# Earlier cut-over for the first expert blocks (14 instead of 10), finer split of the last batch's routing and block-table work, and its new place inside the vector engine's block step

A Trainium2 kernel in raw Bass, reviewed for correctness before it was run.

## The reference

~~~python
import numpy as np
import jax
import jax.numpy as jnp
def _softmax(x, axis=-1):
    return jax.nn.softmax(x, axis=axis)
def _gelu(x):
    return jax.nn.gelu(x, approximate=True)
def _silu(x):
    return jax.nn.silu(x)
def _sigmoid(x):
    return jax.nn.sigmoid(x)
def _layernorm(x, axis=-1, eps=1e-05):
    m = jnp.mean(x, axis=axis, keepdims=True)
    v = jnp.var(x, axis=axis, keepdims=True)
    return (x - m) / jnp.sqrt(v + eps)
def _scatter_add(tgt, idx, src, axis=0):
    return tgt.at[idx].add(src)
def _segment_sum(src, seg, n):
    return jax.ops.segment_sum(src, seg, n)
kernel_name = 'mk_adaln_d1_jaxref_r8_59bf88'
def setup_inputs(seed: int=0):
    np.random.seed(seed)
    _w = jnp.asarray
    def _L0_attn_setup():
        import math
        import jax, jax.numpy as jnp
        import numpy as np
        HEAD_DIM = 128
        NUM_HEADS = 16
        ROPE_BASE = 10000.0
        def _rope_tables(seq_len, dim, dtype):
            inv_freq = 1.0 / ROPE_BASE ** (jnp.arange(0, dim, 2, dtype=jnp.float32) / dim)
            t = jnp.arange(seq_len, dtype=jnp.float32)
            freqs = jnp.einsum('i,j->ij', t, inv_freq)
            emb = jnp.concatenate([freqs, freqs], axis=-1)
            return (jnp.cos(emb).astype(dtype), jnp.sin(emb).astype(dtype))
        def _rotate_half(x):
            x1, x2 = jnp.split(x, 2, axis=-1)
            return jnp.concatenate([-x2, x1], axis=-1)
        def _apply_rope(x, cos, sin):
            return x * cos[None, :, None, :] + _rotate_half(x) * sin[None, :, None, :]
        key = jax.random.key(seed)
        k1, k2, k3 = jax.random.split(key, 3)
        B, S, dim = (2, 256, 256)
        out_dim = (NUM_HEADS + 2 * NUM_HEADS) * HEAD_DIM
        x = jax.random.normal(k1, (B, S, dim), dtype=jnp.float32)
        w_qkv = jax.random.normal(k2, (out_dim, dim), dtype=jnp.float32) * 0.02
        w_out = jax.random.normal(k3, (dim, NUM_HEADS * HEAD_DIM), dtype=jnp.float32) * 0.02
        return {'x': x, 'w_qkv': w_qkv, 'w_out': w_out}
    _L0_attn_in = _L0_attn_setup()
    def _L0_ffn_setup():
        import jax, jax.numpy as jnp
        import numpy as np
        JITTER_EPS = 0.01
        NUM_EXPERTS = 8
        TOP_K = 2
        HIDDEN = 256
        INTER = 512
        def _routing(logits):
            top2_vals, top2_idx = jax.lax.top_k(logits, TOP_K)
            def one_multiplier(thresh, base_scores, sel):
                factor = jnp.maximum(jnp.abs(logits), thresh)
                jitter_mask = (thresh - logits) / factor > 2.0 * JITTER_EPS
                s = jnp.where(jitter_mask, -jnp.inf, base_scores)
                p = jax.nn.softmax(s, axis=-1)
                return jnp.take_along_axis(p, sel[:, None], axis=-1)
            m1 = one_multiplier(top2_vals[:, 0:1], logits, top2_idx[:, 0])
            sel0_onehot = jax.nn.one_hot(top2_idx[:, 0], logits.shape[-1], dtype=bool)
            scores2 = jnp.where(sel0_onehot, -jnp.inf, logits)
            m2 = one_multiplier(top2_vals[:, 1:2], scores2, top2_idx[:, 1])
            multiplier = jnp.concatenate([m1, m2], axis=-1)
            return (multiplier, top2_idx)
        key = jax.random.key(seed)
        ks = jax.random.split(key, 5)
        B, S = (2, 256)
        hidden_states = jax.random.normal(ks[0], (B, S, HIDDEN), dtype=jnp.float32)
        scale_h = 1.0 / np.sqrt(HIDDEN)
        scale_i = 1.0 / np.sqrt(INTER)
        gate_w = jax.random.normal(ks[1], (NUM_EXPERTS, HIDDEN), dtype=jnp.float32) * scale_h
        w1 = jax.random.normal(ks[2], (NUM_EXPERTS, INTER, HIDDEN), dtype=jnp.float32) * scale_h
        w3 = jax.random.normal(ks[3], (NUM_EXPERTS, INTER, HIDDEN), dtype=jnp.float32) * scale_h
        w2 = jax.random.normal(ks[4], (NUM_EXPERTS, HIDDEN, INTER), dtype=jnp.float32) * scale_i
        return {'hidden_states': hidden_states, 'gate_w': gate_w, 'w1': w1, 'w2': w2, 'w3': w3}
    _L0_ffn_in = _L0_ffn_setup()
    _L0_c = _w((lambda *s: np.random.randn(*s).astype(np.float32) * 0.05)(8, 256))
    _L0_wmod = _w((lambda *s: np.random.randn(*s).astype(np.float32) * 0.05)(256, 6 * 256) * 256 ** (-0.5))
    _d = {'L0_attn_x': _L0_attn_in['x'], 'L0_attn_w_qkv': _L0_attn_in['w_qkv'], 'L0_attn_w_out': _L0_attn_in['w_out'], 'L0_ffn_gate_w': _L0_ffn_in['gate_w'], 'L0_ffn_w1': _L0_ffn_in['w1'], 'L0_ffn_w2': _L0_ffn_in['w2'], 'L0_ffn_w3': _L0_ffn_in['w3'], 'L0_c': _L0_c, 'L0_wmod': _L0_wmod}
    _x0 = _d['L0_attn_x']
    _d['L0_attn_x'] = jax.random.normal(jax.random.fold_in(jax.random.key(seed), 1), (8, 256, 256), dtype=_x0.dtype)
    del _x0
    return _d
def reference(L0_attn_x, L0_attn_w_qkv, L0_attn_w_out, L0_ffn_gate_w, L0_ffn_w1, L0_ffn_w2, L0_ffn_w3, L0_c, L0_wmod):
    def _L0_attn_ref(x, w_qkv, w_out):
        import math
        import jax, jax.numpy as jnp
        import numpy as np
        HEAD_DIM = 128
        NUM_HEADS = 16
        ROPE_BASE = 10000.0
        def _rope_tables(seq_len, dim, dtype):
            inv_freq = 1.0 / ROPE_BASE ** (jnp.arange(0, dim, 2, dtype=jnp.float32) / dim)
            t = jnp.arange(seq_len, dtype=jnp.float32)
            freqs = jnp.einsum('i,j->ij', t, inv_freq)
            emb = jnp.concatenate([freqs, freqs], axis=-1)
            return (jnp.cos(emb).astype(dtype), jnp.sin(emb).astype(dtype))
        def _rotate_half(x):
            x1, x2 = jnp.split(x, 2, axis=-1)
            return jnp.concatenate([-x2, x1], axis=-1)
        def _apply_rope(x, cos, sin):
            return x * cos[None, :, None, :] + _rotate_half(x) * sin[None, :, None, :]
        B, S, _ = x.shape
        H, D = (NUM_HEADS, HEAD_DIM)
        qkv = jnp.einsum('bsd,od->bso', x, w_qkv)
        qkv = qkv.reshape(B, S, 3 * H, D)
        q = qkv[:, :, :H, :]
        k = qkv[:, :, H:2 * H, :]
        v = qkv[:, :, 2 * H:, :]
        cos, sin = _rope_tables(S, D, x.dtype)
        q = _apply_rope(q, cos, sin)
        k = _apply_rope(k, cos, sin)
        scale = 1.0 / math.sqrt(D)
        logits = jnp.einsum('bqhd,bkhd->bhqk', q, k) * scale
        attn = jax.nn.softmax(logits.astype(jnp.float32), axis=-1).astype(logits.dtype)
        out = jnp.einsum('bhqk,bkhd->bqhd', attn, v)
        out = out.reshape(B, S, H * D)
        return jnp.einsum('bso,do->bsd', out, w_out)
    def _L0_ffn_ref(hidden_states, gate_w, w1, w2, w3):
        import jax, jax.numpy as jnp
        import numpy as np
        JITTER_EPS = 0.01
        NUM_EXPERTS = 8
        TOP_K = 2
        HIDDEN = 256
        INTER = 512
        def _routing(logits):
            top2_vals, top2_idx = jax.lax.top_k(logits, TOP_K)
            def one_multiplier(thresh, base_scores, sel):
                factor = jnp.maximum(jnp.abs(logits), thresh)
                jitter_mask = (thresh - logits) / factor > 2.0 * JITTER_EPS
                s = jnp.where(jitter_mask, -jnp.inf, base_scores)
                p = jax.nn.softmax(s, axis=-1)
                return jnp.take_along_axis(p, sel[:, None], axis=-1)
            m1 = one_multiplier(top2_vals[:, 0:1], logits, top2_idx[:, 0])
            sel0_onehot = jax.nn.one_hot(top2_idx[:, 0], logits.shape[-1], dtype=bool)
            scores2 = jnp.where(sel0_onehot, -jnp.inf, logits)
            m2 = one_multiplier(top2_vals[:, 1:2], scores2, top2_idx[:, 1])
            multiplier = jnp.concatenate([m1, m2], axis=-1)
            return (multiplier, top2_idx)
        B, S, H = hidden_states.shape
        x = hidden_states.reshape(-1, H)
        logits = jnp.einsum('th,eh->te', x, gate_w)
        multiplier, top2_idx = _routing(logits)
        out = jnp.zeros_like(x)
        for e in range(NUM_EXPERTS):
            w_e = jnp.sum(multiplier * (top2_idx == e), axis=-1)
            h = jax.nn.silu(x @ w1[e].T) * (x @ w3[e].T)
            out = out + w_e[:, None] * (h @ w2[e].T)
        return out.reshape(B, S, H)
    x = L0_attn_x
    mod = (_silu(L0_c) @ L0_wmod).reshape(L0_c.shape[0], 6, 1, -1)
    sa, ca, ga, sb, cb, gb = (mod[:, 0], mod[:, 1], mod[:, 2], mod[:, 3], mod[:, 4], mod[:, 5])
    ga = (2 * (ga >= 0) - 1) * jnp.maximum(jnp.abs(ga), 0.25)
    gb = (2 * (gb >= 0) - 1) * jnp.maximum(jnp.abs(gb), 0.25)
    h = _layernorm(x, axis=-1) * (1 + ca) + sa
    x = x + ga * _L0_attn_ref(h, L0_attn_w_qkv, L0_attn_w_out)
    h = _layernorm(x, axis=-1) * (1 + cb) + sb
    x = x + gb * _L0_ffn_ref(h, L0_ffn_gate_w, L0_ffn_w1, L0_ffn_w2, L0_ffn_w3)
    return x
_drawn_inputs = setup_inputs
def setup_inputs(seed=0):
    import zlib
    import numpy as np
    out = dict(_drawn_inputs(seed))
    spreads = {}
    factors = {'L0_attn_w_qkv': 4.686, 'L0_attn_w_out': 4.424}
    for name, (base, spread) in spreads.items():
        noise = np.random.default_rng([zlib.crc32(name.encode()), seed]).standard_normal(out[name].shape)
        drawn = base * np.exp(spread * noise) if base else spread * noise
        out[name] = jnp.asarray(drawn.astype(out[name].dtype))
    for name, factor in factors.items():
        out[name] = (out[name] * factor).astype(out[name].dtype)
    return out
~~~

## The kernel before

This version passed the check below.

Parts that the change does not touch are left out, as marked.

~~~python
from contextlib import ExitStack
import concourse.bass as bass
from concourse import mybir
F32 = mybir.dt.float32
F16 = mybir.dt.float16
I32 = mybir.dt.int32
ALU = mybir.AluOpType
ACT = mybir.ActivationFunctionType
AX = mybir.AxisListType
P = 128
B, S, D = 8, 256, 256
H, DH = 16, 128
E, F = 8, 512
T = B * S
NT = T // P
TT = S // P
KT = D // P
NMOD = 6
EPS = 1e-5
GATE_FLOOR = 0.25
W_UP = 64.0
V_UP = 16.0
P_UP = 256.0
O_UP = 16.0
PASSES = ((0, 0), (0, 1), (1, 0))
HQ = 4
NG = H // HQ
FT = F // P
FW = 2 * KT * F + FT * D
FPART = FW // NG
NB = 2 * T // P + E - 1
EARLY = 10
assert ((B - 1) * S * 2 - E * (P - 1)) // P >= EARLY
XS = T + P
XW = D + 2
G_UP = 16.0
FAR = 3.0e38
JITTER = 0.02
M16_AT, EXP_AT, ROUTE_OPS, TABLE_OPS = 13, 14, 26, 23
TABLE_AT = {"count": 0, "experts": 14, "first rows": 17}
CHAIN = {"first": 0, "second": 7, "both": 12, "kept": 15, "weights": 17, "rows": 22}
LATE = ["gate", "add", "statistics", "moments", "normalise", "shift", "transpose", "logits",
        "first", "second", "both", "kept", "weights", "rows", "scatter 0", "scatter 1"]
PREP = ["normalise", "transpose", "modulate", "low half"]
BETWEEN = {-2: ["gate", "add", "statistics", "moments"], -1: ["normalise"], 0: ["shift", "transpose"],
           1: ["logits", "first"], 2: ["second", "both"], 3: ["kept", "weights"],
           4: ["rows", "scatter 0"], 5: ["scatter 1", "count", "tails 0"],
           6: ["experts", "first rows", "tails 1"]}
assert [p for k in BETWEEN for p in BETWEEN[k] if p in LATE] == LATE
TABLE_STAGES = ("count", "experts", "first rows")
TABLE = 24 + E * NT + 2 * NB * E + NT + NB
YR = 2 * (T + 1)
WCOLS = H * 3 * KT * DH
WALL = WCOLS + H * D
NCH = 16
CH = WALL // NCH
ORDER = (0, 1, 2, 3, 12, 4, 5, 6, 7, 13, 8, 9, 10, 14, 11, 15)
STAGES = 3
assert len(ORDER) == NCH and WALL - WCOLS == 4 * CH and WCOLS == 12 * CH
def chunks_before(i):
    if i == -HQ:
        return range(1, STAGES)
    n = STAGES + (i + HQ - 1)
    return range(n, n + 1) if n < NCH else ()
def chunks_for(i):
    heads = min(i + 5, H)
    used = set(range(-(-heads * 3 * KT * DH // CH)))
    if i > 0:
        used |= {12 + n for n in range((i - 1) // (CH // D) + 1)}
    return 1 + max(ORDER.index(n) for n in used)
def build(nc, x, c, wmod, rope, wall, gate_w, fw, table, out, mscr, wscr, xrows, yrows):
    with ExitStack() as ctx:
        def sb(name, shape, dt=F32):
            return ctx.enter_context(nc.sbuf_tensor(name, shape, dt))
        def bank(name):
            return ctx.enter_context(nc.psum_tensor(name, [P, 512], F32))
        def sem(name):
            return ctx.enter_context(nc.semaphore(name))
        arena = sb("arena", [P, E * 2 * FW], F16)
        spans = (2 * WCOLS, 2 * B * KT * S, 2 * H * D, 2 * H * S)
        assert sum(spans) == E * 2 * FW
        cuts = [sum(spans[:i]) for i in range(5)]
        qkv16 = arena[:, cuts[0]:cuts[1]].rearrange("p (a n) -> p a n", a=2)
        hT = arena[:, cuts[1]:cuts[2]].rearrange("p (a b k s) -> p a b k s", a=2, b=B, k=KT)
# ... lines 85 to 88 left out
        xs = sb("xs", [P, NT, D])
        stage = sb("stage", [P, 1 + STAGES, CH])
        split16 = sb("split16", [P, 2, FPART], F16)
        rope_sb = sb("rope_sb", [P, 2, TT * 2 * DH])
# ... lines 93 to 204 left out
        tails, tails_zero, tails_zero_too, coding, coded, code_out, held_done = (
            sem(n) for n in ("tails", "tails_zero", "tails_zero_too", "coding", "coded", "code_out", "held_done"))
        yg_in = [sem(f"yg_in{i}") for i in range(B)]
        gb_in, stored = sem("gb_in"), sem("stored")
        fin_first, fin_both, fin_gated, fin_done = (
            sem(n) for n in ("fin_first", "fin_both", "fin_gated", "fin_done"))
        block = ctx.enter_context(nc.Block())
        def batch_steps(n, step, late, prep, first=None):
            for g in range(NG):
                for j in range(HQ):
                    if first:
                        first(g * HQ + j)
                    step(n * H + (g * HQ + j), j, n, g * HQ + j, g)
                    if late:
                        late(n - 1, LATE[g * HQ + j])
                    if prep and g * HQ + j < len(PREP):
                        prep(n + 1, PREP[g * HQ + j])
        def run_heads(step, late, prep, first, eng):
            for piece in PREP:
                prep(0, piece)
            for i in range(-HQ, 0):
                first(i)
                step(i, i % HQ, 0, i, 0)
            batch_steps(0, step, None, prep, first)
            with eng.Fori(1, B - 1) as n:
                batch_steps(n, step, late, prep)
            batch_steps(B - 1, step, late, None)
            late(B - 1, "project")
        def head_out(half, h):
            return oT[:, half, h, :]
        def weights_chunk(half, n):
            if n * CH < WCOLS:
                return qkv16[:, half, n * CH:(n + 1) * CH]
            first = (n * CH - WCOLS) // D
            return wo16[:, half, first:first + CH // D, :].rearrange("p h n -> p (h n)")
        def exists(i, ahead):
            return not isinstance(i, int) or 0 <= i + ahead < B * H
        def at(i, b, h, ahead):
            if isinstance(i, int):
                return divmod(i + ahead, H)
            if h + ahead < H:
                return b, h + ahead
            return b + 1, h + ahead - H
        def wait(eng, s, value):
            if not (isinstance(value, int) and value <= 0):
                eng.wait_ge(s, value)
        def all_blocks(step, late, eng):
            for k in range(-2, 8):
                step(k, k % 2, (k - k % 2) // 2, k % 4)
                for piece in BETWEEN.get(k, ()):
                    late(B - 1, piece)
            with eng.Fori(2, (NB - 4) // 4) as r:
                for j in range(4):
                    step(r * 4 + j, j % 2, r * 2 + j // 2, j)
            for k in range((NB - 4) // 4 * 4, NB):
                step(k, k % 2, k // 2, k % 4)
        def has(k, ahead):
            return not isinstance(k, int) or 0 <= k + ahead < NB
        def zero_tails(eng, first):
            eng.wait_ge(tails, 1)
            for e in (first, first + 1):
                row = eng.value_load(free_i[0:1, e:e + 1], min_val=e * XS, max_val=e * XS + T)
                eng.dma_start(xrows[bass.ds(row, P), :], zeros[:, :]) \
                    .then_inc(tails_zero if e < E // 2 else tails_zero_too, 16)
        @block.sync
        def _(sp):
            xt = x.rearrange("(t p) n -> p t n", p=P)
            sp.dma_start(xs[:, 0:TT, :], xt[:, 0:TT, :]).then_inc(x_in, 16)
            def chunk_in(n):
                if n >= STAGES:
                    sp.wait_ge(w_lo, n + 1 - STAGES)
                sp.dma_start(stage[:, 1 + n % STAGES, :], wall[:, ORDER[n] * CH:(ORDER[n] + 1) * CH]) \
                    .then_inc(w_in[n % STAGES], 16)
            for n in range(STAGES):
# ... lines 279 to 281 left out
            chunk_in(STAGES + 1)
            sp.dma_start(stage[:, 0, 0:FPART], fw[0, :, 0:FPART]).then_inc(fw_in, 16)
            for n in range(STAGES + 2, 13):
                chunk_in(n)
# ... lines 286 to 290 left out
            def part_out(b, g):
                sp.wait_ge(fw_lo, b * NG + (g + 1))
                dst = wscr[b, :, :, g * FPART:(g + 1) * FPART] if isinstance(b, int) else \
                    wscr[bass.ds(b, 1), :, :, g * FPART:(g + 1) * FPART].squeeze(0)
                sp.dma_start(dst, split16[:, :, :]).then_inc(fw_out, 16)
            def part_in(b, g):
                src = fw[b, :, g * FPART:(g + 1) * FPART] if isinstance(b, int) else \
                    fw[bass.ds(b, 1), :, g * FPART:(g + 1) * FPART].squeeze(0)
                sp.dma_start(stage[:, 0, 0:FPART], src).then_inc(fw_in, 16)
            def next_part(b, g):
                part_out(b, g)
# ... lines 302 to 332 left out
            for j in range(2):
                sp.wait_ge(y_st[j], 16 * ((NB + 1 - j) // 2))
            results = yrows[0:YR].rearrange("(q r) n -> r q n", q=2)
            def fetch(b):
# ... lines 337 to 347 left out
        def _(pool):
# ... lines 349 to 352 left out
            pool.memset(ones16[:, :], 1.0).then_inc(consts, 1)
            pool.dma_start(table_sb[:, :], table).then_inc(scattered, 16)
            pool.wait_ge(consts, 5)
            pool.affine_select(out=ident[:, :], in_=ident[:, :], compare_op=ALU.not_equal, fill=1.0,
# ... lines 357 to 374 left out
            def step(i, j, b, h, g):
# ... lines 376 to 384 left out
                if exists(i, 2):
                    e = ex[:, (j + 2) % 2, :, :]
                    pool.wait_ge(rsummed, i + 3)
                    pool.tensor_tensor(e, e, rsum[:, (j + 2) % 2, :].unsqueeze(2).to_broadcast([P, TT, S]),
                                       ALU.mult).then_inc(normed, 1)
            def late(b, piece):
                if piece == "moments":
                    pool.wait_ge(l2_mv, (b + 1) * (TT + 1))
                    pool.tensor_tensor(rstd[:, 0:TT], mv[:, 0:TT, 1], half_neg[:, 0:TT], ALU.pow) \
                        .then_inc(l2_rstd, 1)
                if piece == "normalise":
                    pool.wait_ge(scattered, b * 64 + 16)
                    pool.wait_ge(l2_z, (b + 1) * TT)
                    pool.wait_ge(m_in, (b + 1) * 16)
                    pool.tensor_tensor(h2[:, :, 0:D], z[:, :, :], mB[:, 2:3, :].to_broadcast([P, TT, D]),
                                       ALU.mult).then_inc(h2_done, 1)
                if piece == "shift":
                    pool.wait_ge(h2_done, b * 2 + 1)
                    pool.tensor_tensor(h2[:, :, 0:D], h2[:, :, 0:D], mB[:, 3:4, :].to_broadcast([P, TT, D]),
                                       ALU.add).then_inc(h2_done, 1)
                if piece in ("tails 0", "tails 1"):
                    zero_tails(pool, 4 + 2 * int(piece[-1]))
# ... lines 407 to 409 left out
                if piece in ("scatter 0", "scatter 1"):
                    q = int(piece[-1])
                    for t in range(TT):
                        pool.indirect_dma_start(
                            xrows, bass.IndirectOffsetOnAxis(ap=slot_i[:, q, t:t + 1], axis=0),
                            h2[:, t, :], None).then_inc(scattered, 16)
            run_heads(step, late, prep, first, pool)
            def put(k, j, r, part):
                if has(k, 0):
# ... lines 419 to 423 left out
                    pool.indirect_dma_start(
                        yrows, bass.IndirectOffsetOnAxis(ap=code_i[:, j:j + 1], axis=0),
                        y_sb[:, j, :], None).then_inc(y_st[j], 16)
            all_blocks(put, late, pool)
            for b in range(B):
# ... lines 429 to 434 left out
        def _(act):
# ... lines 436 to 464 left out
            def step(i, j, b, h, g):
# ... lines 466 to 478 left out
                if exists(i, 0):
                    act.wait_ge(pv_mm, i + 1)
                    act.activation(head_out(0, h), b_pv[:, 0:S], ACT.Copy,
                                   scale=O_UP / (P_UP * V_UP)).then_inc(o_hi, 1)
                if isinstance(i, int) and i < H:
                    chunks(chunks_before(i + 1))
                if j == 0 and exists(i, -1):
                    part_high(b * NG + g - 1)
                if exists(i, 1):
# ... lines 488 to 491 left out
                if exists(i, 2):
# ... lines 493 to 496 left out
                    for t in range(TT):
                        e = act.activation(ex[:, k, t, :], b_s[:, t * S:(t + 1) * S], ACT.Exp,
                                           bias=nmax[:, k, t:t + 1], accum_out=esum[:, k, t:t + 1])
                    e.then_inc(exped, 1)
            def late(b, piece):
                if piece == "project":
                    part_high(B * NG - 1)
                if piece == "transpose":
                    act.wait_ge(h2_t, b + 1)
                    act.activation(h2T[:, :, :], b_ln[:, :].rearrange("p (k s) -> p k s", k=KT), ACT.Copy) \
                        .then_inc(h2_copy, 1)
                if piece in ("tails 0", "tails 1"):
                    zero_tails(act, 2 * int(piece[-1]))
                if piece == "kept":
                    act.wait_ge(rt, b * ROUTE_OPS + EXP_AT)
                    act.activation(ediff[:, :, :, :], diff[:, :, :, :], ACT.Exp).then_inc(rt_exp, 1)
            run_heads(step, late, prep, first, act)
            act.wait_ge(btab_done, 1)
            act.wait_ge(scattered, (B - 1) * 64 + 16)
            def get(k, slot):
                start = act.value_load(btab[0:1, 1, bass.ds(k, 1)], min_val=0, max_val=E * XS - P)
                act.dma_start(xg[:, slot, :], xrows[bass.ds(start, P), :]).then_inc(xg_in[slot], 16)
            get(0, 0)
            get(1, 1)
            def ffn(k, j, r, part):
                if has(k, 2):
                    act.wait_ge(xt_mm, k + 3)
                    wait(act, b_mm, k + 1)
                    act.activation(xT[:, j, 0, :, :], b_t[:, 0:D].rearrange("p (k s) -> p k s", k=KT),
                                   ACT.Copy).then_inc(x_hi, 1)
                if has(k, 4) and not (isinstance(k, int) and EARLY - 4 <= k < EARLY - 2):
                    act.wait_ge(coded, k + 3)
                    get(k + 4, j)
                if has(k, 0):
                    act.wait_ge(gt_mm, k + 1)
                    wait(act, y_mm, k)
                    act.activation(gT[:, 0, :, :], b_pt[:, :].rearrange("p (k s) -> p k s", k=FT), ACT.Copy,
# ... lines 534 to 539 left out
                if has(k, 0):
                    act.wait_ge(y_mm, k + 1)
                    wait(act, y_st[j], r * 16)
                    act.activation(y_sb[:, j, :], b_pv[:, 0:D], ACT.Copy).then_inc(y_out, 1)
                if isinstance(k, int) and k == EARLY - 3:
                    act.wait_ge(coded, EARLY)
                    act.wait_ge(btab_done, 2)
                    act.wait_ge(scattered, B * 64 + 16)
                    act.wait_ge(tails_zero, 16 * (E // 2))
                    act.wait_ge(tails_zero_too, 16 * (E - E // 2))
                    get(EARLY, 0)
                    get(EARLY + 1, 1)
            all_blocks(ffn, late, act)
            for t in range(NT):
                y = yg[:, t // TT, 0, t % TT, :]
# ... lines 555 to 557 left out
        def _(dve):
            def low_half(out, full, scale, hi):
                return dve.scalar_tensor_tensor(out=out, in0=full, scalar=scale, in1=hi,
                                                op0=ALU.mult, op1=ALU.subtract)
            def statistics(a, b):
                before = dve_stats[0]
                for t in range(a, b):
# ... lines 565 to 568 left out
                dve.wait_ge(ln_mv, before + b - a)
                dve.tensor_scalar(mv[:, a:b, 1], mv[:, a:b, 1], EPS, None, ALU.add).then_inc(ln_mv, 1)
                dve_stats[0] += b - a + 1
            dve_stats = [0]
# ... lines 573 to 576 left out
            dve.scalar_tensor_tensor(out=c_tanh[:, :], in0=c_tanh[:, :], scalar=1.0, in1=c_sb[:, :],
                                     op0=ALU.add, op1=ALU.mult).then_inc(c_s, 1)
            dve.wait_ge(c_s, 1)
            dve.tensor_scalar(c_silu[:, :, :], c_tanh[:, :].rearrange("p (k b) -> p k b", k=KT), 0.5, None,
                              ALU.mult).then_inc(c_s, 1)
            mod_ps = b_qk[:, 0:2 * KT * B].rearrange("p (m b) -> p m b", b=B)
            def prep(b, piece):
                if piece == "normalise":
                    dve.wait_ge(ln_rstd, b + 1 if isinstance(b, int) else 3)
                    if not isinstance(b, int) or b > 0:
                        dve.wait_ge(ln_lo, b)
                    for t in range(TT):
                        tile = bass.ds(b * TT + t, 1)
                        dve.tensor_scalar(hmod[:, t, :], xs[:, tile, :].squeeze(1),
                                          mv[:, tile, 0:1].squeeze(1), rstd[:, tile],
                                          ALU.subtract, ALU.mult).then_inc(ln_z, 1)
                    if isinstance(b, int) and b == 0:
                        dve.wait_ge(mod_mm, 1)
# ... lines 595 to 599 left out
                if piece == "modulate":
                    dve.wait_ge(ln_hi, b * KT + KT)
                    for kt in range(KT):
                        dve.tensor_scalar(hmod[:, kt, :], b_ln[:, kt * S:(kt + 1) * S],
                                          modT[:, KT + kt, bass.ds(b, 1)], modT[:, kt, bass.ds(b, 1)],
                                          ALU.mult, ALU.add).then_inc(ln_mod, 1)
            def chunks(places):
                for n in places:
# ... lines 608 to 613 left out
            def first(i):
                chunks(chunks_before(i))
                if i == -2:
                    dve.wait_ge(g_mm, 1)
                    dve.tensor_scalar(m_row[:, 2, :], b_pv[0:B, 0:D], 1.0, None, ALU.add).then_inc(g_done, 1)
                    dve.tensor_copy(m_row[:, 3, :], b_pv[0:B, D:2 * D]).then_inc(g_done, 1)
                if i == -1:
# ... lines 621 to 624 left out
                if i == 0:
# ... lines 626 to 628 left out
                    dve.scalar_tensor_tensor(out=m_row[:, 0:2, :], in0=g_sign[:, :].rearrange("b (k n) -> b k n", k=2),
                                             scalar=-unit, in1=g_abs[:, :].rearrange("b (k n) -> b k n", k=2),
                                             op0=ALU.add, op1=ALU.mult).then_inc(g_done, 1)
                if i == -1:
                    dve.wait_ge(scattered, 16)
                    dve.tensor_copy(base[:, :], t_base)
                    dve.wait_ge(x_rest_in, 16)
                    statistics(TT, 2 * TT)
                if HQ <= i < HQ + B - 2:
                    statistics((i - 2) * TT, (i - 1) * TT)
            qk4 = b_qk[:, :].rearrange("p (a f d) -> p a f d", a=TT * 2, f=2)
            def part_low(part):
                dve.wait_ge(fw_hi, part + 1)
                low_half(split16[:, 1, :], stage[:, 0, 0:FPART], W_UP, split16[:, 0, :]).then_inc(fw_lo, 1)
            def step(i, j, b, h, g):
                if exists(i, 2):
# ... lines 645 to 662 left out
                    low_half(head_out(1, h), b_pv[:, 0:S], O_UP / (P_UP * V_UP), head_out(0, h)) \
                        .then_inc(o_lo, 1)
                if exists(i, 2):
                    dve.wait_ge(s_mm, i + 3)
                    wait(dve, exped, i + 1)
                    dve.tensor_reduce(nmax[:, j % 2, :], b_s[:, :].rearrange("p (t s) -> p t s", t=TT),
                                      AX.X, ALU.max, negate=True).then_inc(maxed, 1)
                if exists(i, 1):
                    dve.wait_ge(pt_hi, i + 2)
                    low_half(pT[:, 1, :, :], b_pt[:, :].rearrange("p (k s) -> p k s", k=KT), P_UP,
                             pT[:, 0, :, :]).then_inc(pt_lo, 1)
                if exists(i, 2):
                    dve.wait_ge(exped, i + 3)
                    wait(dve, normed, i + 1)
                    dve.reciprocal(rsum[:, j % 2, :], esum[:, j % 2, :]).then_inc(rsummed, 1)
                if j == 0 and exists(i, -1):
                    part_low(b * NG + g - 1)
            def table(stage, early):
                steps = [TABLE_AT[stage] + (0 if early else TABLE_OPS)]
                def link(ins):
                    steps[0] += 1
                    ins.then_inc(bt, 1)
                    dve.wait_ge(bt, steps[0])
                first = 0 if early else EARLY
                n = EARLY if early else NB - EARLY
                blocks = slice(first, first + n)
                def over_blocks(v):
                    return v.unsqueeze(1).to_broadcast([P, n, E])
                if stage == "count":
                    link(dve.tensor_tensor(cnt[:, :], base[:, :], t_base, ALU.subtract))
                    ks = slice(1, NT) if early else slice(0, NT)
                    link(dve.tensor_tensor(over[:, :, ks], cnt[:, :].unsqueeze(2).to_broadcast([P, E, ks.stop - ks.start]),
                                           t_thr[:, :, ks], ALU.is_ge if early else ALU.is_gt))
                    link(dve.tensor_reduce(cnt[:, :], over[:, :, ks], AX.X, ALU.add))
                    if not early:
                        link(dve.tensor_tensor(cnt[:, :], cnt[:, :], gone[:, :], ALU.subtract))
                    link(dve.tensor_copy(ends[:, 0, :], cnt[:, :]))
                    q = 0
                    for d in (1, 2, 4):
                        link(dve.tensor_copy(ends[:, 1 - q, 0:d], ends[:, q, 0:d]))
                        link(dve.tensor_tensor(ends[:, 1 - q, d:E], ends[:, q, d:E], ends[:, q, 0:E - d], ALU.add))
                        q = 1 - q
                    assert q == 1
                    link(dve.tensor_tensor(shift[:, :], ends[:, q, :], cnt[:, :], ALU.subtract))
                    if early:
                        link(dve.tensor_scalar(gone[:, :], shift[:, :], -1.0, float(EARLY), ALU.mult, ALU.add))
                        link(dve.scalar_tensor_tensor(out=gone[:, :], in0=gone[:, :], scalar=0.0, in1=cnt[:, :],
                                                      op0=ALU.max, op1=ALU.min))
                    else:
                        link(dve.tensor_tensor(shift[:, :], shift[:, :], gone[:, :], ALU.subtract))
                    link(dve.scalar_tensor_tensor(out=shift[:, :], in0=shift[:, :], scalar=float(P), in1=t_base,
                                                  op0=ALU.mult, op1=ALU.subtract))
                if stage == "experts":
                    link(dve.tensor_tensor(bcmp[:, 0:n, :], t_blk[:, 0:n, :], over_blocks(ends[:, 1, :]), ALU.is_ge))
                    link(dve.tensor_reduce(bexp[:, 0:n], bcmp[:, 0:n, :], AX.X, ALU.add))
                    link(dve.tensor_scalar(bexp[:, 0:n], bexp[:, 0:n], E - 1.0, None, ALU.min))
                if stage == "first rows":
                    link(dve.tensor_tensor(bcmp[:, 0:n, :], t_exp[:, 0:n, :],
                                           bexp[:, 0:n].unsqueeze(2).to_broadcast([P, n, E]), ALU.is_equal))
                    link(dve.tensor_tensor(bcmp[:, 0:n, :], bcmp[:, 0:n, :], over_blocks(shift[:, :]), ALU.mult))
                    link(dve.tensor_reduce(brow[:, 0:n], bcmp[:, 0:n, :], AX.X, ALU.add))
                    link(dve.scalar_tensor_tensor(out=brow[:, 0:n], in0=t_blk[:, 0:n, 0], scalar=float(P),
                                                  in1=brow[:, 0:n], op0=ALU.mult, op1=ALU.subtract))
                    link(dve.tensor_scalar(btab[:, 1, blocks], brow[:, 0:n], base[:, E - 1:E], None, ALU.min))
                    link(dve.tensor_scalar(bfirst[:, blocks], bexp[:, 0:n], -1.0, float(E), ALU.mult, ALU.add))
                    dve.tensor_copy(btab[:, 0, blocks], bexp[:, 0:n]).then_inc(btab_done, 1)
                    assert steps[0] == (TABLE_OPS if early else 2 * TABLE_OPS)
            def late(b, piece):
                tiles = bass.ds(b * TT, TT)
                done = [CHAIN.get(piece, 0)]
                def link(ins):
                    done[0] += 1
                    ins.then_inc(rt, 1)
                    dve.wait_ge(rt, b * ROUTE_OPS + done[0])
                if piece == "project":
                    part_low(B * NG - 1)
                if piece in LATE[-3:] and isinstance(b, int) and b == B - 2:
                    table(TABLE_STAGES[LATE[-3:].index(piece)], early=True)
                if piece in TABLE_STAGES:
                    table(piece, early=False)
                if piece == "gate":
                    dve.wait_ge(o_mm, b + 1)
                    dve.wait_ge(m_in, (b + 1) * 16)
                    dve.tensor_tensor(gated[:, :, :], b_acc[:, :].rearrange("p (t n) -> p t n", t=TT),
                                      mB[:, 0:1, :].to_broadcast([P, TT, D]), ALU.mult) \
                        .then_inc(gate_done, 1)
                if piece == "add":
                    dve.wait_ge(gate_done, b + 1)
                    dve.tensor_tensor(z[:, :, :], xs[:, tiles, :], gated[:, :, :], ALU.add) \
                        .then_inc(x1_done, 1)
                if piece == "statistics":
                    dve.wait_ge(x1_done, b + 1)
                    for t in range(TT):
                        dve.bn_stats(stats[:, t, :], z[:, t, :]).then_inc(l2_stat, 1)
                if piece == "moments":
                    dve.wait_ge(l2_stat, (b + 1) * TT)
                    dve.tensor_tensor(xs[:, tiles, :], xs[:, tiles, :], gated[:, :, :], ALU.add)
                    for t in range(TT):
                        dve.bn_aggr(mv[:, t, :], stats[:, t, :]).then_inc(l2_mv, 1)
                    dve.wait_ge(l2_mv, b * (TT + 1) + TT)
                    dve.tensor_scalar(mv[:, 0:TT, 1], mv[:, 0:TT, 1], EPS, None, ALU.add).then_inc(l2_mv, 1)
                if piece == "normalise":
                    dve.wait_ge(l2_rstd, b + 1)
                    for t in range(TT):
                        dve.tensor_scalar(z[:, t, :], z[:, t, :], mv[:, t, 0:1], rstd[:, t:t + 1],
                                          ALU.subtract, ALU.mult).then_inc(l2_z, 1)
                if piece == "first":
                    dve.wait_ge(logit_mm, b + 1)
                    dve.tensor_scalar(h2[:, :, D], t_token[:, tiles], 1.0, None, ALU.mult)
                    link(dve.tensor_copy(lg[:, 0, :, :], b_ln[:, 0:TT * E].rearrange("p (t e) -> p t e", e=E)))
                if piece in ("first", "second"):
                    q = ("first", "second").index(piece)
                    best = (h2[:, :, D + 1], second[:, :])[q]
                    link(dve.tensor_reduce(top[:, q, :], lg[:, q, :, :], AX.X, ALU.max))
                    link(dve.tensor_tensor(hit[:, :, :], lg[:, q, :, :],
# ... lines 778 to 782 left out
                if piece == "first":
                    link(dve.scalar_tensor_tensor(out=lg[:, 1, :, :], in0=sel[:, 0, :, :], scalar=-FAR,
                                                  in1=lg[:, 0, :, :], op0=ALU.mult, op1=ALU.add))
                topb = top[:, :, :].unsqueeze(3).to_broadcast([P, 2, TT, E])
                if piece == "both":
# ... lines 788 to 797 left out
                ranks = b_ln[:, 32:32 + (TT + 1) * E].rearrange("p (t e) -> p t e", e=E)
                if piece == "weights":
                    dve.wait_ge(rt_exp, b + 1)
                    link(dve.tensor_tensor(keep[:, :, :, :], keep[:, :, :, :], ediff[:, :, :, :], ALU.mult))
                    link(dve.tensor_reduce(psum_[:, :, :], keep[:, :, :, :], AX.X, ALU.add))
                    link(dve.reciprocal(wts[:, :, tiles], psum_[:, :, :]))
                    dve.wait_ge(rank_mm, b + 1)
                    link(dve.tensor_tensor(row[:, :, :], ranks[:, 0:TT, :],
                                           base[:, :].unsqueeze(1).to_broadcast([P, TT, E]), ALU.add))
                    link(dve.tensor_tensor(base[:, :], base[:, :], ranks[:, TT, :], ALU.add))
                    if isinstance(b, int) and b == B - 1:
                        dve.tensor_copy(free_i[:, :], base[:, :]).then_inc(tails, 1)
                if piece == "rows":
                    for q in range(2):
                        link(dve.tensor_tensor(srow[:, q, :, :], sel[:, q, :, :], row[:, :, :], ALU.mult))
                    link(dve.tensor_reduce(slot[:, :, :], srow[:, :, :, :], AX.X, ALU.add))
                    link(dve.tensor_scalar(slot_i[:, :, :], slot[:, :, :], 1.0, None, ALU.mult))
                    assert done[0] == ROUTE_OPS
            run_heads(step, late, prep, first, dve)
            def ffn(k, j, r, part):
                if has(k, 2):
# ... lines 819 to 822 left out
                    dve.scalar_tensor_tensor(out=spare[:, j:j + 1], in0=xg[:, j, D:D + 1], scalar=0.0,
                                             in1=t_spare[:, col], op0=ALU.is_equal, op1=ALU.mult) \
                        .then_inc(coding, 1)
                    dve.wait_ge(coding, k * 2 + 6)
                    dve.scalar_tensor_tensor(out=code[:, col], in0=code[:, col], scalar=xg[:, j, D:D + 1],
                                             in1=spare[:, j:j + 1], op0=ALU.add, op1=ALU.add) \
                        .then_inc(coded, 1)
                    dve.wait_ge(x_hi, k + 3)
                    low_half(xT[:, j, 1, :, :], b_t[:, 0:D].rearrange("p (k s) -> p k s", k=KT), 1.0,
                             xT[:, j, 0, :, :]).then_inc(x_lo, 1)
                if has(k, 0):
                    dve.wait_ge(coded, k + 1)
                    wait(dve, y_st[j], r * 16)
                    dve.tensor_scalar(code_i[:, j:j + 1], code[:, bass.ds(k, 1)], 1.0, None, ALU.mult) \
                        .then_inc(code_out, 1)
                    dve.wait_ge(g_hi, k + 1)
                    low_half(gT[:, 1, :, :], b_pt[:, :].rearrange("p (k s) -> p k s", k=FT),
                             G_UP / (2 * W_UP * W_UP), gT[:, 0, :, :]).then_inc(g_lo, 1)
                if has(k, 1):
                    dve.wait_ge(tanhed, k + 2)
                    wait(dve, gg_done, k + 1)
                    dve.scalar_tensor_tensor(out=ua[:, :], in0=th[:, :], scalar=1.0, in1=b_a[(j + 1) % 2][:, :],
                                             op0=ALU.add, op1=ALU.mult).then_inc(u_done, 1)
                if has(k, 1):
                    dve.wait_ge(u_done, k + 2)
                    dve.wait_ge(b_mm, k + 2)
                    dve.tensor_tensor(gg[:, :], ua[:, :], b_s[:, :], ALU.mult).then_inc(gg_done, 1)
            all_blocks(ffn, late, dve)
            def add_result(b):
                rows = xs[:, b * TT:(b + 1) * TT, :]
                dve.wait_ge(fin_gated, b + 1)
                dve.tensor_tensor(rows, rows, yg[:, b, 1, :, :], ALU.add).then_inc(fin_done, 1)
            for b in range(B):
                for t in range(TT):
                    y = yg[:, b, :, t, :]
                    tile = b * TT + t
                    dve.wait_ge(fin_first, tile + 1)
                    dve.scalar_tensor_tensor(out=y[:, 1, :], in0=y[:, 1, :], scalar=wts[:, 1, tile:tile + 1],
                                             in1=y[:, 0, :], op0=ALU.mult, op1=ALU.add).then_inc(fin_both, 1)
                if b > 0:
                    add_result(b - 1)
            add_result(B - 1)
        @block.tensor
        def _(pe):
            pe.wait_ge(c_s, 2)
            pe.wait_ge(wmod_in, 16)
# ... lines 869 to 902 left out
            def tokens(b, t):
                return lambda a, k: hT[:, a, b, k, t * P:(t + 1) * P] if isinstance(b, int) else \
                    hT[:, a, bass.ds(b, 1), k, t * P:(t + 1) * P].squeeze(1)
            def weights(h, first, step, width):
                start = h * (3 * KT * DH) + first
                return lambda a, k: qkv16[:, a, bass.ds(start + k * step, width)]
# ... lines 909 to 919 left out
            def step(i, j, b, h, g):
# ... lines 921 to 964 left out
                if exists(i, 1):
# ... lines 966 to 971 left out
                    m.then_inc(pt_mm, 1)
            def late(b, piece):
                if piece == "project":
                    project(b * H + H - 1, b, H - 1)
# ... lines 976 to 1000 left out
            def expert(k):
                return pe.value_load(btab[0:1, 0, bass.ds(k, 1)], min_val=0, max_val=E - 1)
            def ffn(k, j, r, part):
                if has(k, 2):
                    pe.wait_ge(xg_in[j], r * 16 + 32)
# ... lines 1006 to 1037 left out
def kernel(**inputs):
# ... lines 1039 to 1064 left out
    table = np.concatenate([np.tile(E - e, TT), e * XS, np.tile(P * np.arange(NT), E),
                            np.repeat(blk, E), np.tile(e, NB)]).astype(np.float32)
    token = np.arange(T, dtype=np.float32).reshape(NT, P).T + 1
    spare = np.arange(NB * P, dtype=np.float32).reshape(NB, P).T + YR - (T + 1)
    table = np.concatenate([np.tile(table, (P, 1)), token, spare], axis=1)
# ... lines 1070 to 1074 left out
    aps = [nc.dram_tensor(k, t.shape, F32, kind="ExternalInput").ap() for k, t in data.items()]
    out = nc.dram_tensor("out_x", (B, S, D), F32, kind="ExternalOutput").ap()
    scratch = [nc.dram_tensor(k, shape, dt, kind="Internal").ap() for k, shape, dt in (
# ... lines 1078 to 1083 left out
~~~

## The change

The expert phase should start with 14 blocks whose rows are already complete after the first B-2 batches, so the early block table is built from one batch fewer and spread over more pieces of the attention loop. The last batch's routing and the late table are cut into smaller pieces and spread over fourteen unrolled block steps rather than ten. On the vector engine those pieces move into the middle of the block step, after the low half of `gT`, so that they fill time otherwise spent waiting for the tanh and the next matmuls.

~~~diff
--- before.py
+++ after.py
@@ -28,27 +28,27 @@
 FT = F // P
 FW = 2 * KT * F + FT * D
 FPART = FW // NG
 NB = 2 * T // P + E - 1
-EARLY = 10
-assert ((B - 1) * S * 2 - E * (P - 1)) // P >= EARLY
+EARLY = 14
+assert ((B - 2) * S * 2 - E * (P - 1)) // P >= EARLY
 XS = T + P
 XW = D + 2
 G_UP = 16.0
 FAR = 3.0e38
 JITTER = 0.02
 M16_AT, EXP_AT, ROUTE_OPS, TABLE_OPS = 13, 14, 26, 23
-TABLE_AT = {"count": 0, "experts": 14, "first rows": 17}
 CHAIN = {"first": 0, "second": 7, "both": 12, "kept": 15, "weights": 17, "rows": 22}
 LATE = ["gate", "add", "statistics", "moments", "normalise", "shift", "transpose", "logits",
         "first", "second", "both", "kept", "weights", "rows", "scatter 0", "scatter 1"]
 PREP = ["normalise", "transpose", "modulate", "low half"]
-BETWEEN = {-2: ["gate", "add", "statistics", "moments"], -1: ["normalise"], 0: ["shift", "transpose"],
-           1: ["logits", "first"], 2: ["second", "both"], 3: ["kept", "weights"],
-           4: ["rows", "scatter 0"], 5: ["scatter 1", "count", "tails 0"],
-           6: ["experts", "first rows", "tails 1"]}
+BETWEEN = {-2: ["gate", "add"], -1: ["statistics", "moments"], 0: ["normalise"], 1: ["shift"],
+           2: ["transpose"], 3: ["logits", "first"], 4: ["second"], 5: ["both"], 6: ["kept", "weights"],
+           7: ["rows", "scatter 0"], 8: ["scatter 1", "count"], 9: ["sum", "tails 0"],
+           10: ["shifts", "experts", "tails 1"], 11: ["first rows"]}
 assert [p for k in BETWEEN for p in BETWEEN[k] if p in LATE] == LATE
-TABLE_STAGES = ("count", "experts", "first rows")
+TABLE_AT = {"count": (0, 0), "sum": (4, 5), "shifts": (10, 11), "experts": (14, 14), "first rows": (17, 17)}
+EARLY_TABLE = {5: "count", 6: "sum", 7: "shifts", 8: "experts", 14: "first rows"}
 TABLE = 24 + E * NT + 2 * NB * E + NT + NB
 YR = 2 * (T + 1)
 WCOLS = H * 3 * KT * DH
 WALL = WCOLS + H * D
@@ -248,13 +248,14 @@
         def wait(eng, s, value):
             if not (isinstance(value, int) and value <= 0):
                 eng.wait_ge(s, value)
         def all_blocks(step, late, eng):
-            for k in range(-2, 8):
+            for k in range(-2, 12):
                 step(k, k % 2, (k - k % 2) // 2, k % 4)
-                for piece in BETWEEN.get(k, ()):
-                    late(B - 1, piece)
-            with eng.Fori(2, (NB - 4) // 4) as r:
+                if late:
+                    for piece in BETWEEN.get(k, ()):
+                        late(B - 1, piece)
+            with eng.Fori(3, (NB - 4) // 4) as r:
                 for j in range(4):
                     step(r * 4 + j, j % 2, r * 2 + j // 2, j)
             for k in range((NB - 4) // 4 * 4, NB):
                 step(k, k % 2, k // 2, k % 4)
@@ -511,9 +512,9 @@
                     act.wait_ge(rt, b * ROUTE_OPS + EXP_AT)
                     act.activation(ediff[:, :, :, :], diff[:, :, :, :], ACT.Exp).then_inc(rt_exp, 1)
             run_heads(step, late, prep, first, act)
             act.wait_ge(btab_done, 1)
-            act.wait_ge(scattered, (B - 1) * 64 + 16)
+            act.wait_ge(scattered, (B - 2) * 64 + 16)
             def get(k, slot):
                 start = act.value_load(btab[0:1, 1, bass.ds(k, 1)], min_val=0, max_val=E * XS - P)
                 act.dma_start(xg[:, slot, :], xrows[bass.ds(start, P), :]).then_inc(xg_in[slot], 16)
             get(0, 0)
@@ -677,9 +678,9 @@
                     dve.reciprocal(rsum[:, j % 2, :], esum[:, j % 2, :]).then_inc(rsummed, 1)
                 if j == 0 and exists(i, -1):
                     part_low(b * NG + g - 1)
             def table(stage, early):
-                steps = [TABLE_AT[stage] + (0 if early else TABLE_OPS)]
+                steps = [TABLE_AT[stage][0] if early else TABLE_OPS + TABLE_AT[stage][1]]
                 def link(ins):
                     steps[0] += 1
                     ins.then_inc(bt, 1)
                     dve.wait_ge(bt, steps[0])
@@ -696,15 +697,17 @@
                     link(dve.tensor_reduce(cnt[:, :], over[:, :, ks], AX.X, ALU.add))
                     if not early:
                         link(dve.tensor_tensor(cnt[:, :], cnt[:, :], gone[:, :], ALU.subtract))
                     link(dve.tensor_copy(ends[:, 0, :], cnt[:, :]))
+                if stage == "sum":
                     q = 0
                     for d in (1, 2, 4):
                         link(dve.tensor_copy(ends[:, 1 - q, 0:d], ends[:, q, 0:d]))
                         link(dve.tensor_tensor(ends[:, 1 - q, d:E], ends[:, q, d:E], ends[:, q, 0:E - d], ALU.add))
                         q = 1 - q
                     assert q == 1
-                    link(dve.tensor_tensor(shift[:, :], ends[:, q, :], cnt[:, :], ALU.subtract))
+                if stage == "shifts":
+                    link(dve.tensor_tensor(shift[:, :], ends[:, 1, :], cnt[:, :], ALU.subtract))
                     if early:
                         link(dve.tensor_scalar(gone[:, :], shift[:, :], -1.0, float(EARLY), ALU.mult, ALU.add))
                         link(dve.scalar_tensor_tensor(out=gone[:, :], in0=gone[:, :], scalar=0.0, in1=cnt[:, :],
                                                       op0=ALU.max, op1=ALU.min))
@@ -735,11 +738,11 @@
                     ins.then_inc(rt, 1)
                     dve.wait_ge(rt, b * ROUTE_OPS + done[0])
                 if piece == "project":
                     part_low(B * NG - 1)
-                if piece in LATE[-3:] and isinstance(b, int) and b == B - 2:
-                    table(TABLE_STAGES[LATE[-3:].index(piece)], early=True)
-                if piece in TABLE_STAGES:
+                if isinstance(b, int) and b == B - 2 and LATE.index(piece) in EARLY_TABLE:
+                    table(EARLY_TABLE[LATE.index(piece)], early=True)
+                if piece in TABLE_AT:
                     table(piece, early=False)
                 if piece == "gate":
                     dve.wait_ge(o_mm, b + 1)
                     dve.wait_ge(m_in, (b + 1) * 16)
@@ -837,8 +840,11 @@
                         .then_inc(code_out, 1)
                     dve.wait_ge(g_hi, k + 1)
                     low_half(gT[:, 1, :, :], b_pt[:, :].rearrange("p (k s) -> p k s", k=FT),
                              G_UP / (2 * W_UP * W_UP), gT[:, 0, :, :]).then_inc(g_lo, 1)
+                if isinstance(k, int):
+                    for piece in BETWEEN.get(k - 1, ()):
+                        late(B - 1, piece)
                 if has(k, 1):
                     dve.wait_ge(tanhed, k + 2)
                     wait(dve, gg_done, k + 1)
                     dve.scalar_tensor_tensor(out=ua[:, :], in0=th[:, :], scalar=1.0, in1=b_a[(j + 1) % 2][:, :],
@@ -846,9 +852,9 @@
                 if has(k, 1):
                     dve.wait_ge(u_done, k + 2)
                     dve.wait_ge(b_mm, k + 2)
                     dve.tensor_tensor(gg[:, :], ua[:, :], b_s[:, :], ALU.mult).then_inc(gg_done, 1)
-            all_blocks(ffn, late, dve)
+            all_blocks(ffn, None, dve)
             def add_result(b):
                 rows = xs[:, b * TT:(b + 1) * TT, :]
                 dve.wait_ge(fin_gated, b + 1)
                 dve.tensor_tensor(rows, rows, yg[:, b, 1, :, :], ALU.add).then_inc(fin_done, 1)
~~~

## The check

The check is the build for the chip, then a run in the instruction-level simulator with its race detector on. The run must end, and the outputs must be finite and agree with the reference within bounds. The ways it can end:

A. it passes
B. a data race: two accesses to the same memory (SBUF, PSUM or DRAM) that nothing orders, a PSUM bank conflict among them
C. a semaphore race: a wait that different increments can meet, or an increment or clear that is not ordered with a wait and can change what the wait sees
D. deadlock or hang: instructions wait on each other for ever, whether the build finds the cycle, the simulator stops, or the run times out
E. NaN or inf turns up in an output or on the way
F. wrong values: finite, but they differ from the reference by more than the check allows
G. a read of memory that was never written or still holds another tile's data, or an access out of bounds
H. the build refuses the kernel: no space, an operand or instruction that the hardware rules do not allow, or a check of the builder such as low-precision accumulation
I. the chip stops the program with an error

## The review, before the run

**Early table, counts.** For b = B-2, "count" now runs at LATE index 5 ("shift"), before that batch's "weights" updates `base`. It therefore sees 6 batches. The assert gives (6·512 − 8·127)//128 = 2056//128 = 16, which is at least 14. Safe.

**`bt` chain.** Early: count 4, sum 6 (to 10), shifts 4 (to 14), experts 3 (to 17), first rows 6 (to 23 = `TABLE_OPS`). Late: count 5, sum 6 (to 11), shifts 3 (to 14), experts 17, first rows 23. Both columns of `TABLE_AT` agree with this. Early "first rows" reads `base` after the "weights" of B-2. It only clamps with it, and full early blocks lie below either value. Safe.

**`scattered`.** The Activation engine now waits for (B-2)·64+16 = 400. The Pool engine's "normalise" of batch B-2 waits for the same 400 before that batch's scatters are issued, so later increments cannot stand in for earlier ones. Rows scattered by the last two batches lie past the full blocks read early. Safe.

**`xg` slots.** `get(k + 4, j)` is skipped for k = 10 and 11. At k = EARLY-3 = 11, `get(EARLY, 0)` and `get(EARLY + 1, 1)` refill the slots after `coded` >= 14 and `xt_mm` >= 14. EARLY is even, so slot parity holds. `Fori(3, 8)` starts at block 12, and the tail runs 32 to 38 with NB = 39. Safe.

**Cross-engine order of the moved pieces.** On Vector, the pieces of BETWEEN[k] run inside `ffn(k + 1)`. The other engines run theirs after their own step k.
- Activation's "kept" after step 6 needs `rt` at 14. That belongs to "both" (12 to 15), which Vector runs in `ffn(6)`. No cycle.
- Pool's scatter after `put(7)` needs "rows", in Vector's `ffn(8)`. That step needs only `put(6)`. No cycle.
- Pool's "normalise" after `put(0)` needs `l2_z` from Vector's `ffn(1)`, which does not need `put(1)`. No cycle.
- The rank matmul's place on PE is not shown, so it is only likely to be sound.

**Least trusted place: the last key of BETWEEN on Vector.** The pieces are now issued only by

`if isinstance(k, int): for piece in BETWEEN.get(k - 1, ()): late(B - 1, piece)`

and `all_blocks(ffn, None, dve)` no longer issues any. The unrolled range is `range(-2, 12)`, so the integer k runs from -2 to 11 and the looked-up keys from -3 to 10. Key 11, `["first rows"]`, would need an integer k = 12. Block 12 is the first trip of `Fori(3, ...)`, where `k = r * 4 + j` is a runtime value and `isinstance(k, int)` is false. The final unrolled steps look up keys 31 to 37, which do not exist.

The late `table("first rows", early=False)` is therefore never emitted. Its closing assert is skipped with it, so the build does not notice.

**Consequence.** `btab_done` has one increment per "first rows". The early one brings it to 1, and nothing brings it to 2. Activation at the end of its step 11 executes `act.wait_ge(btab_done, 2)` and stays there. Blocks 14 and 15 are never fetched, so `xg_in` stops rising. PE stops at `pe.wait_ge(xg_in[j], r * 16 + 32)` for block 14, and Vector and Pool starve behind it. The store of the result is never reached.

Using `BETWEEN.get(k, ())`, or moving "first rows" to key 10, would put it in Vector's `ffn(11)`. Activation could then pass the wait.

**Other risks.** No dtype, layout or scale changes. Aliasing of `gated` with buffers used in the block step cannot be seen in the shown lines. It would matter because "moments" now follows the first `ua` and `gg` writes.

Chances: A 3%, B 4%, C 2%, D 86%, E 1%, F 2%, G 1%, H 1%, I 0%.

Forecast: D

## The result

The version deadlocked.

~~~text
DeadlockException: Deadlock detected!
simulate(): machine quiescent with 5 timeline(s) still parked — deadlock:
  core 0 I-11858: parked on SemWait { wait: SyncWait { sync_type: semaphore, id: 174, ant_name: Some("xg_in0"), wait_mode: sem_ge_reg, wait_value: None, wait_reg: Some("DVE_tmp_4655") }, receive_overhead_ns: 11 }
  core 0 I-12123: parked on SemWait { wait: SyncWait { sync_type: semaphore, id: 174, ant_name: Some("xg_in0"), wait_mode: sem_ge_reg, wait_value: None, wait_reg: Some("PE_tmp_10114") }, receive_overhead_ns: 12 }
  core 0 I-217: parked on SemWait { wait: SyncWait { sync_type: semaphore, id: 176, ant_name: Some("y_st0"), wait_mode: sem_ge_imm, wait_value: Some(320), wait_reg: None }, receive_overhead_ns: 0 }
  core 0 I-2555: parked on SemWait { wait: SyncWait { sync_type: semaphore, id: 173, ant_name: Some("btab_done"), wait_mode: sem_ge_imm, wait_value: Some(2), wait_reg: None }, receive_overhead_ns: 4 }
  core 0 I-912: parked on SemWait { wait: SyncWait { sync_type: semaphore, id: 186, ant_name: Some("y_out"), wait_mode: sem_ge_reg, wait_value: None, wait_reg: Some("Pool_tmp_909") }, receive_overhead_ns: 8 }
  The program has branches, so an instruction said to be still to come may never run.
  Core 0: ACT is stuck at I-2555 (EventSemaphore, just before kernel.py:518): btab_done (Sem173) is 1 and must be >= 2. Everything found on this core that adds to it has run; DVE I-4300 (TensorCopy, kernel.py:731) is the last in program order.
  Core 0: PE is stuck at I-12123 (FusedRegOps, just before kernel.py:1014): xg_in0 (Sem174) is 112 and must be >= 128. ACT I-2570 (DMACopy, kernel.py:519) would add 16, but comes 6 instructions after I-2555, where ACT is stuck; 4 more instructions would add to it.
  Core 0: DVE is stuck at I-11858 (FusedRegOps, just before kernel.py:824): xg_in0 (Sem174) is 112 and must be >= 128. ACT I-2570 (DMACopy, kernel.py:519) would add 16, but comes 6 instructions after I-2555, where ACT is stuck; 4 more instructions would add to it.
  Core 0: SP is stuck at I-217 (EventSemaphore, just before kernel.py:340): y_st0 (Sem176) is 96 and must be >= 320. PL I-916 (DMACopy, kernel.py:425) would add 16, but comes 3 instructions after I-912, where PL is stuck; 5 more instructions would add to it.
  Core 0: PL is stuck at I-912 (EventSemaphore, just before kernel.py:423): y_out (Sem186) is 12 and must be >= 13. ACT I-2634 (Activation, kernel.py:544) would add 1, but comes 29 instructions after I-2555, where ACT is stuck; 10 more instructions would add to it.
~~~

## The repair

A later version passed the same check. Against the failing version:

~~~diff
--- before.py
+++ after.py
@@ -37,20 +37,20 @@
 FAR = 3.0e38
 JITTER = 0.02
 M16_AT, EXP_AT, ROUTE_OPS, TABLE_OPS = 13, 14, 26, 23
 CHAIN = {"first": 0, "second": 7, "both": 12, "kept": 15, "weights": 17, "rows": 22}
 LATE = ["gate", "add", "statistics", "moments", "normalise", "shift", "transpose", "logits",
         "first", "second", "both", "kept", "weights", "rows", "scatter 0", "scatter 1"]
 PREP = ["normalise", "transpose", "modulate", "low half"]
 BETWEEN = {-2: ["gate", "add"], -1: ["statistics", "moments"], 0: ["normalise"], 1: ["shift"],
            2: ["transpose"], 3: ["logits", "first"], 4: ["second"], 5: ["both"], 6: ["kept", "weights"],
-           7: ["rows", "scatter 0"], 8: ["scatter 1", "count"], 9: ["sum", "tails 0"],
-           10: ["shifts", "experts", "tails 1"], 11: ["first rows"]}
+           7: ["rows", "scatter 0", "count"], 8: ["scatter 1", "sum"],
+           9: ["shifts", "experts", "tails 0"], 10: ["first rows", "tails 1"]}
 assert [p for k in BETWEEN for p in BETWEEN[k] if p in LATE] == LATE
 TABLE_AT = {"count": (0, 0), "sum": (4, 5), "shifts": (10, 11), "experts": (14, 14), "first rows": (17, 17)}
 EARLY_TABLE = {5: "count", 6: "sum", 7: "shifts", 8: "experts", 14: "first rows"}
 TABLE = 24 + E * NT + 2 * NB * E + NT + NB
 YR = 2 * (T + 1)
 WCOLS = H * 3 * KT * DH
 WALL = WCOLS + H * D
 NCH = 16
 CH = WALL // NCH
~~~

## Why

**The fault.** The wait and the increment that should release it are on different engines, so each is placed in its own program first.

Activation, the waiter, runs its own step and then its own pieces through `all_blocks`. Inside step 11, because `EARLY - 3` is 11, it comes after `y_sb` of block 11 to

`act.wait_ge(btab_done, 2)`

and only then issues `get(EARLY, 0)` and `get(EARLY + 1, 1)`.

The increments of `btab_done` come from the last instruction of "first rows" in `table`, on Vector. The early table gives one and the late table should give the other. In this version Vector calls `all_blocks(ffn, None, dve)`, which issues no pieces. They come only from inside `ffn`:

`if isinstance(k, int): for piece in BETWEEN.get(k - 1, ()): late(B - 1, piece)`

`range(-2, 12)` gives integers k from -2 to 11, so the keys looked up are -3 to 10. The late "first rows" stands under key 11. That would need an integer k of 12, but block 12 is `r * 4 + j` with r = 3, j = 0 in `Fori(3, ...)`, a runtime value. The unrolled tail looks up 31 to 37. The late "first rows" is therefore never emitted, and no engine holds back a pending increment: the program has none. The assert on `2 * TABLE_OPS` sits in the same stage and disappears with it.

**The message.** The tool says `btab_done (Sem173) is 1 and must be >= 2` and that everything found that adds to it has run. The other parked engines follow from Activation.
- `xg_in0` is 112, seven loads of 16, for blocks 0, 2, ..., 12. PE and Vector both want 128. That is `r * 16 + 32` with the step's r equal to 6, so both are in block 12 and look ahead to block 14. Activation's load of block 14 lies behind its wait.
- `y_out` is 12, for blocks 0 to 11. Pool wants 13, which is block 12, from a later Activation step.
- `y_st0` is 96, six stores. Sync wants 320, the full count for even blocks.

**The repair.** The line that cures it is

`10: ["first rows", "tails 1"]`

Key 10 is looked up at k = 11, so Vector emits the late "first rows" inside `ffn(11)`, after the low half of `gT`. The second increment then exists, and it comes before Vector's block 12, where it would wait for block 14. This is a real cure, because the missing table entries are now written as well as signalled.

With the lookup at `k - 1`, the last key has to be 10 or less. Looking up key 11 in `ffn(12)` would not have helped by itself. Vector parks near the start of that step on rows that Activation fetches only after its wait (not run).

Moving "count", "sum", "shifts" and "experts" to keys 7, 8 and 9 keeps the chain in order and spreads the work. Under their old keys, 8 to 10, they were already emitted, so those moves are not what ends the deadlock. "tails 0" and "tails 1" keep keys 9 and 10.

**Not settled.** The failing run stopped before the output was stored, so it does not settle values or races. The later version keeps `EARLY = 14`, the earlier table and Vector's mid-step pieces, and passes. Whether moving only "first rows" would have passed was not run.

## On a chip

It would hang on a chip as well, since by the code Activation waits for a count that no instruction in the program supplies. The Trainium skill's "Debugging Trainium Hangs" lists unsatisfiable semaphore waits among the usual causes of kernel hangs. No chip run is shown.

## The review in hindsight

The forecast was right. The step that decided it was to count which keys the new Vector line can look up: integers -2 to 11 give keys -3 to 10, while BETWEEN ends at 11. The review then took the missing "first rows" to `btab_done`, to Activation's step 11 and to PE's wait for block 14, all of which the tool's counts bear out. It also saw that the closing assert vanished with the stage.

There is one small flaw. It wrote that "Vector and Pool starve behind it", meaning PE. The run shows Vector parked on `xg_in0` itself, just as PE is, and Pool parked on `y_out`, which Activation would raise. All three follow from Activation's wait, and the printed Activation and Pool code already pointed that way for Pool.

Of its two proposed fixes, moving "first rows" to key 10 is the one in the passing version, together with other moves. `BETWEEN.get(k, ())` was not run; it would shift every Vector piece one step earlier.

## What to carry to other kernels

When work is scheduled from a dictionary keyed by loop index and the lookup is shifted, as with `k - 1`, list the keys the loop really reaches and compare them with the keys that exist. `.get(k, ())` passes over the difference in silence, and an assert inside the skipped piece is skipped too. An assert outside the loop that every piece was issued would catch it at build time. Then count, for each wait, the increments that are actually emitted, not those the source seems to contain.
